# A change to a kernel

A Trainium2 kernel in raw Bass. Each change is traced through the code before it is run; then its result is given, and at the end why.

## The inputs

The reference program's inputs, by name, type and shape:

~~~text
x: float32 [128, 64, 256]
adj: float32 [64, 64]
L0_gnn_Wg0: float32 [256, 256]
L0_gnn_bg0: float32 [256]
L0_gnn_Wg1: float32 [256, 256]
L0_gnn_bg1: float32 [256]
L0_gnn_Wih: float32 [4, 1024, 256]
L0_gnn_Whh: float32 [4, 1024, 256]
L0_gnn_bih: float32 [4, 1024]
L0_gnn_bhh: float32 [4, 1024]
L1_gnn_W1: float32 [512, 256]
L1_gnn_b1: float32 [512]
L1_gnn_g1: float32 [512]
L1_gnn_be1: float32 [512]
L1_gnn_W2: float32 [256, 512]
L1_gnn_b2: float32 [256]
L1_gnn_g2: float32 [256]
L1_gnn_be2: float32 [256]
L2_gnn_W_lin: float32 [256, 256]
L2_gnn_W_val: float32 [256, 256]
L2_gnn_a: float32 [4, 64]
L2_gnn_W_out: float32 [256, 256]
L2_gnn_src: int32 [512]
L2_gnn_dst: int32 [512]
L3_gnn_W1: float32 [256, 128]
L3_gnn_b1: float32 [128]
L3_gnn_W2: float32 [128, 256]
L3_gnn_b2: float32 [256]
~~~

## The kernel

This version passes the check below. Parts that the changes do not touch are left out, as marked.

~~~python
import concourse.bass as bass
from concourse import mybir
from contextlib import ExitStack
F32 = mybir.dt.float32
F32R = mybir.dt.float32r
ALU = mybir.AluOpType
ACT = mybir.ActivationFunctionType
AX = mybir.AxisListType
P = 128
N = 64
D = 256
HALF = N // 2
# ... lines 13 to 15 left out
        self.eng, self.sem, self.n = eng, sem, 0
    def at(self, count):
        self.n = count
    def after(self, instruction):
        instruction.then_inc(self.sem, 1)
        self.n = self.n + 1
        self.eng.wait_ge(self.sem, self.n)
def constants(nc, sem, ctx, adj, adj_t):
    def sb(name, shape):
        return ctx.enter_context(nc.sbuf_tensor(name, shape, F32))
    c = dict(ident=sb("ident", [P, P]), ones=sb("ones", [P, P]), below=sb("below", [N, N]),
             sub=sb("sub", [N, N]), sup=sb("sup", [N, N]), far=sb("far", [N, N]),
             adj_t2=sb("adj_t2", [P, P]), adj2=sb("adj2", [P, P]),
             basis2=sb("basis2", [P, P]), basis_t2=sb("basis_t2", [P, P]))
# ... lines 30 to 61 left out
        def sb(name, shape):
            return ctx.enter_context(nc.sbuf_tensor(name, shape, F32))
        def ps(name, shape):
            return ctx.enter_context(nc.psum_tensor(name, shape, F32))
        ident, ones = c["ident"], c["ones"]
        I, ONE = ident[0:N, 0:N], ones[0:N, :]
# ... lines 68 to 70 left out
        x, root = sb("x", [N, 16]), sb("root", [N, 1])
# ... lines 72 to 81 left out
        terms, norms, norm_root, diag, v_row, reflector, ah, ah_copied, hah = (sem("hh_" + n) for n in (
            "terms", "norms", "root", "diag", "v_row", "reflector", "ah", "ah_copied", "hah"))
# ... lines 84 to 247 left out
                    s.after(v.tensor_copy(c["basis2"][h, h], pa[h, 0:N]))
                    s.after(v.tensor_copy(c["basis_t2"][h, h], pd[h, 0:N]))
# ... lines 250 to 285 left out
GROUP = 512
GROUPS = ROWS // GROUP
TILES = GROUP // P
C = D // P
SKIP = 4
GATES = 4 * D
def skewed(eng, total, depth, step):
    for it in range(depth + 1):
        step(it, [s for s in range(depth + 1) if 0 <= it - s < total])
    with eng.Fori(depth + 1, total) as it:
        step(it, list(range(depth + 1)))
    for it in range(total, total + depth):
        step(it, [s for s in range(depth + 1) if 0 <= it - s < total])
def group_of(t, g):
    return t[:, g] if isinstance(g, int) else t[:, bass.ds(g, 1)].rearrange("p g a b -> p (g a) b")
def product(t, out, left, right, start, stop):
    t.matmul(out, left[0], right[0], start=start, stop=False)
    t.matmul(out, left[1], right[0], start=False, stop=False)
    return t.matmul(out, left[0], right[1], start=False, stop=stop)
def graph_layers(nc, sem, c, hT, x, wg0, bg0, wg1, bg1):
    with ExitStack() as ctx:
        def sb(name, shape, dt=F32):
            return ctx.enter_context(nc.sbuf_tensor(name, shape, dt))
        def two(name, shape):
            return sb(name + "_hi", shape, F32R), sb(name + "_lo", shape, F32R)
# ... lines 311 to 317 left out
        xs, ax, h1, pj = two("xs", [P, TILES, D]), two("ax", [P, C, GROUP]), two("h1", [P, C, GROUP]), two("pj", [P, TILES, D])
# ... lines 319 to 322 left out
        xh, xl, m1, axh, axl, p1, h1h, h1l, p2, pjh, pjl, m2, out = (sem("g_" + n) for n in (
            "x_hi", "x_lo", "mix1", "ax_hi", "ax_lo", "project1", "h1_hi", "h1_lo", "project2",
            "pj_hi", "pj_lo", "mix2", "hT"))
# ... lines 326 to 439 left out
def lstm_layers(nc, sem, c, hT, wih, whh, bias):
    with ExitStack() as ctx:
        def sb(name, shape, dt=F32):
            return ctx.enter_context(nc.sbuf_tensor(name, shape, dt))
        def two(name, shape):
            return sb(name + "_hi", shape, F32R), sb(name + "_lo", shape, F32R)
# ... lines 446 to 448 left out
        xs = [two(f"l_x{i}", [P, C, GROUP]) for i in range(2)]
        xf, zero = sb("l_xf", [P, C, GROUP]), sb("l_zero", [P, 1])
        hs = [two(f"l_h{i}", [P, C, GROUP]) for i in range(2)]
        gates, hid = sb("l_gates", [P, C, 4, GROUP]), sb("l_hid", [P, C, GROUP])
# ... lines 453 to 455 left out
        x_hi, x_lo, gate_mm, early, gates_read, cl, tc, hd, h_hi, h_lo, ig, x_row, zeroed = (sem("l_" + n) for n in (
            "x_hi", "x_lo", "gate_mm", "ifg_done", "gates_read", "cell", "tanh_cell", "hidden", "h_hi", "h_lo", "ig", "x_row", "zeroed"))
# ... lines 458 to 461 left out
        def loops(eng, body, before=None):
# ... lines 463 to 483 left out
        with nc.Block() as block:
# ... lines 485 to 578 left out
            def _(dve):
# ... lines 580 to 583 left out
                def body(p, bg, nw, group, first, step, gate, split):
                    n = bg * nw
                    for k in range(p):
                        for j in range(2):
                            unit = (step + k) * 2 + j
                            i_, f_, g_, o_ = (gates[:, j, q, 0:n] for q in range(4))
                            ce, hi = cell[:, j, 0:n], hid[:, j, 0:n]
# ... lines 591 to 613 left out
def steady(i, value):
    return not isinstance(i, int) or value > 0
def split_const(nc, sem, name, pairs):
    hi, lo = sem(name + "_hi"), sem(name + "_lo")
    with nc.Block() as block:
        @block.scalar
        def _(act):
            for src, h, _ in pairs:
# ... lines 622 to 631 stand in the diff
        def sb(n, shape):
# ... lines 633 to 641 stand in the diff
    if steady(g, g):
        dve.wait_ge(nm.out, g)
    v.tensor_tensor(nm.s[:, :, :], psum, nm.res[:, :, :] if res is None else res, ALU.add).then_inc(nm.summed, 1)
    dve.wait_ge(nm.summed, g + 1)
    for r in range(TILES):
        i = v.bn_stats(nm.stats[:, r, :], nm.s[:, r, :])
    i.then_inc(nm.stat, 1)
    dve.wait_ge(nm.stat, g + 1)
    even, odd = nm.stats[:, :, 0:3], nm.stats[:, :, 3:6]
    v.tensor_tensor(nm.tmp[:, 0, :], even[:, :, 1], odd[:, :, 1], ALU.add)
    v.tensor_tensor(nm.tmp[:, 1, :], even[:, :, 1], odd[:, :, 1], ALU.subtract)
    v.tensor_tensor(nm.tmp[:, 2, :], even[:, :, 2], odd[:, :, 2], ALU.add).then_inc(nm.halves, 1)
    dve.wait_ge(nm.halves, g + 1)
    v.tensor_scalar(nm.mv[:, :, 0], nm.tmp[:, 0, :], 0.5, None, ALU.mult)
    v.scalar_tensor_tensor(nm.tmp[:, 3, :], nm.tmp[:, 1, :], 0.25, nm.tmp[:, 1, :], ALU.mult, ALU.mult).then_inc(nm.squared, 1)
    dve.wait_ge(nm.squared, g + 1)
    v.scalar_tensor_tensor(nm.mv[:, :, 1], nm.tmp[:, 2, :], 1.0 / D, nm.tmp[:, 3, :], ALU.mult, ALU.add).then_inc(nm.var, 1)
# ... lines 659 to 671 stand in the diff
def gcn_matrix(nc, sem, c, out):
    with ExitStack() as ctx:
        def sb(name, shape):
            return ctx.enter_context(nc.sbuf_tensor(name, shape, F32))
        a1, tmp, z = sb("gm_a1", [P, P]), sb("gm_tmp", [P, P]), sb("gm_z", [P, 8])
        row = ctx.enter_context(nc.psum_tensor("gm_row", [P, P], F32))
        work, degree, root, scaled, rowed = (sem("gm_" + n) for n in ("chain", "degree", "root", "scaled", "row"))
# ... lines 679 to 692 left out
                v.tensor_scalar(tmp[:, :], c["ident"][:, :], z[:, 5:6], None, ALU.mult).then_inc(scaled, 1)
# ... lines 694 to 703 left out
                nc.tensor.matmul(row[:, :], c["ones"][:, :], tmp[:, :], start=True, stop=True).then_inc(rowed, 1)
# ... lines 705 to 711 left out
def transpose_group(t, out_ps, src, ident, back=False):
    for r in range(TILES):
        for ch in range(C):
            rows, chans = slice(r * P, (r + 1) * P), slice(ch * P, (ch + 1) * P)
            if back:
                i = t.transpose(out_ps[:, ch, rows], src[:, r, chans], ident)
            else:
                i = t.transpose(out_ps[:, r, chans], src[:, ch, rows], ident)
    return i
def norm_into_layer1(nc, sem, c, hT, hidB, x, x1, w1t, b1, par1, mat):
    with ExitStack() as ctx:
        def sb(name, shape, dt=F32):
            return ctx.enter_context(nc.sbuf_tensor(name, shape, dt))
        def two(name, shape):
            return sb(name + "_hi", shape, F32R), sb(name + "_lo", shape, F32R)
        nm = Norm(nc, ctx, sem, "n1")
        w_raw, w, A = sb("w1_raw", [P, C, HID]), two("w1", [P, C, HID]), two("ahat", [P, P])
        hS, ys, ax = sb("hS", [P, C, GROUP]), two("y1", [P, TILES, D]), two("ax1", [P, C, GROUP])
        stats = sb("bn1_stats", [P, HC, GROUPS, 6])
        win = sem("w1_in")
# ... lines 732 to 742 left out
        ps_tr = ctx.enter_context(nc.psum_tensor("n1_tr", [P, TILES, D], F32))
        ps_mix = ctx.enter_context(nc.psum_tensor("n1_mix", [P, C, GROUP], F32))
        ps_hid = ctx.enter_context(nc.psum_tensor("n1_hid", [P, HC, GROUP], F32))
        copied, tr, yh, yl, mix, axh, axl, proj, hid, bn, stored = (sem("n1_" + n) for n in (
            "copied", "transposed", "y_hi", "y_lo", "mix", "ax_hi", "ax_lo", "project", "hidden", "bn", "stored"))
        xv, x1v = (z.rearrange("(g t p) d -> g p t d", p=P, t=TILES) for z in (x, x1))
        with nc.Block() as block:
            @block.sync
            def _(sp):
                for g in range(GROUPS + 1):
                    if g < GROUPS:
                        if g:
                            sp.wait_ge(nm.summed, g)
                        sp.dma_start(nm.res[:, :, :], xv[g]).then_inc(nm.res_in, 16)
                    if g:
                        sp.wait_ge(nm.out, g)
                        sp.dma_start(x1v[g - 1], nm.y[:, :, :]).then_inc(stored, 16)
                sp.wait_ge(stored, 16 * GROUPS)
            @block.scalar
# ... lines 762 to 812 stand in the diff
                i.then_inc(bn, 1)
                dve.wait_ge(bn, GROUPS + 1)
            @block.tensor
# ... lines 816 to 842 stand in the diff
        chain, ready, root = (sem(f"{name}_{n}") for n in ("chain", "eps_set", "root"))
        with nc.Block() as block:
            @block.vector
            def _(dve):
                v = nc.vector
                s = Seq(dve, chain)
                v.memset(eps[:, :], Norm.EPS).then_inc(ready, 1)
# ... lines 850 to 857 stand in the diff
                act.wait_ge(ready, 1)
                nc.scalar.activation(par[:, :, 8], par[:, :, 4], ACT.Sqrt, bias=eps[:, 0:1]).then_inc(root, 1)
def layer1_output(nc, sem, c, hT, hidB, w2t, b2, par1, par2):
    with ExitStack() as ctx:
        def sb(name, shape, dt=F32):
            return ctx.enter_context(nc.sbuf_tensor(name, shape, dt))
        def two(name, shape):
            return sb(name + "_hi", shape, F32R), sb(name + "_lo", shape, F32R)
        w_raw, w, f, flat = sb("w2_raw", [P, HC, D]), two("w2", [P, HC, D]), two("act1", [P, HC, GROUP]), sb("act1_f", [P, HC, GROUP])
        stats = sb("bn2_stats", [P, C, GROUPS, 6])
        win = sem("w2_in")
        with nc.Block() as block:
            @block.sync
            def _(sp):
                sp.dma_start(w_raw[:, :, :], w2t.rearrange("(c p) n -> p c n", p=P)).then_inc(win, 16)
# ... lines 873 to 879 stand in the diff
            def _(act):
                a = nc.scalar
                def fill(g):
                    for m in range(HC):
                        src = group_of(hT if m < C else hidB, g)[:, m % C]
                        if steady(g, g):
                            act.wait_ge(used, g * HC - HC + m + 1)
                        a.activation(f[0][:, m], src, ACT.Relu, bias=par1[:, m, 7:8], scale=par1[:, m, 6:7]).then_inc(fh, 1)
# ... lines 888 to 894 stand in the diff
                        fill(it)
                    if 1 in stages:
                        drain(it - 1)
                skewed(act, GROUPS, 1, step)
            @block.vector
            def _(dve):
                v = nc.vector
                def step(it, stages):
                    if 0 in stages:
                        if steady(it, it):
                            dve.wait_ge(fl, it * HC)
                        for m in range(HC):
                            src = group_of(hT if m < C else hidB, it)[:, m % C]
                            i = v.tensor_scalar(flat[:, m], src, par1[:, m, 6:7], par1[:, m, 7:8], ALU.mult, ALU.add)
                            i.then_inc(scaled, 1)
                        for m in range(HC):
                            dve.wait_ge(scaled, it * HC + m + 1)
                            dve.wait_ge(fh, it * HC + m + 1)
                            v.scalar_tensor_tensor(f[1][:, m], flat[:, m], 0.0, f[0][:, m].bitcast(F32), ALU.max, ALU.subtract).then_inc(fl, 1)
                    if 1 in stages:
                        g = it - 1
# ... lines 916 to 922 stand in the diff
                for m in range(C):
                    i = v.bn_aggr(par2[:, m, 3:5], stats[:, m, :, :].rearrange("p a b -> p (a b)"))
                i.then_inc(bn, 1)
                dve.wait_ge(bn, GROUPS + 1)
            @block.tensor
            def _(pe):
                t = nc.tensor
                def step(g, stages):
# ... lines 931 to 942 stand in the diff
E = 512
EC = E // P
HEADS = 4
DH = D // HEADS
SLOPE = 0.2
BIG = 1e30
def edge_matrices(nc, sem, ctx, c, src_col, dst_col, src_row):
    def out(name, shape, dt=F32):
        return ctx.enter_context(nc.sbuf_tensor(name, shape, dt))
# ... lines 952 to 955 left out
    with ExitStack() as inner:
        def sb(name, shape, dt=F32):
            return inner.enter_context(nc.sbuf_tensor(name, shape, dt))
# ... lines 959 to 963 left out
        by_node, prod, runs, eps = sb("e_by_node", [N, 2, E]), sb("e_prod", [N, E]), sb("e_runs", [P, E]), sb("e_eps", [P, 1])
        ps = [inner.enter_context(nc.psum_tensor(f"e_ps{i}", [P, E], F32)) for i in range(8)]
# ... lines 966 to 1047 left out
def norm_into_projections(nc, sem, c, hT, xq, x1, x2, wq_t, wv_t, par2):
    with ExitStack() as ctx:
        def sb(name, shape, dt=F32):
            return ctx.enter_context(nc.sbuf_tensor(name, shape, dt))
        def two(name, shape):
            return sb(name + "_hi", shape, F32R), sb(name + "_lo", shape, F32R)
        nm = Norm(nc, ctx, sem, "n2")
        w_raw, w = sb("wqv_raw", [P, 2, C, D]), two("wqv", [P, 2, C, D])
        oS, xt = sb("oS", [P, C, GROUP]), two("x2t", [P, C, GROUP])
        win = sem("wqv_in")
# ... lines 1058 to 1068 left out
        ps_tr = ctx.enter_context(nc.psum_tensor("n2_tr", [P, TILES, D], F32))
        ps_t2 = ctx.enter_context(nc.psum_tensor("n2_t2", [P, C, GROUP], F32))
        ps_q = ctx.enter_context(nc.psum_tensor("n2_q", [P, TILES, D], F32))
        ps_v = ctx.enter_context(nc.psum_tensor("n2_v", [P, TILES, D], F32))
        scaled, tr, tr2, xh, xl, proj, qd, vd, stored = (sem("n2_" + n) for n in (
            "scaled", "transposed", "transposed_back", "xt_hi", "xt_lo", "project", "xq", "xv", "stored"))
        x1v, x2v = (z.rearrange("(g t p) d -> g p t d", p=P, t=TILES) for z in (x1, x2))
        def tiles_of(z, g):
            return group_of(z, g).rearrange("p c (h d) -> p (c h) d", d=D)
        with nc.Block() as block:
            @block.sync
            def _(sp):
                for g in range(GROUPS + 1):
                    if g < GROUPS:
                        if g:
                            sp.wait_ge(nm.summed, g)
                        sp.dma_start(nm.res[:, :, :], x1v[g]).then_inc(nm.res_in, 16)
                    if g:
                        sp.wait_ge(nm.out, g)
                        sp.dma_start(x2v[g - 1], nm.y[:, :, :]).then_inc(stored, 16)
                sp.wait_ge(stored, 16 * GROUPS)
            @block.scalar
# ... lines 1091 to 1144 stand in the diff
                            pe.wait_ge(vd, g)
                        for r in range(TILES):
                            s = slice(r * P, (r + 1) * P)
                            for n, dst in enumerate((ps_q, ps_v)):
                                for k in range(C):
# ... lines 1150 to 1160 stand in the diff
SLOTS = PER_Q // 4
def edge_scores(nc, sem, c, m, xq, arow, acol, scores):
    with ExitStack() as ctx:
        def sb(name, shape, dt=F32):
            return ctx.enter_context(nc.sbuf_tensor(name, shape, dt))
        ac, apad, ab = sb("acol", [P, C]), sb("apad", [P, C, SLOTS * 32 + 4]), sb("a_all", [P, D])
        stack = [[sb(f"stack{i}{n}", [P, D], F32R) for n in range(2)] for i in range(2)]
        relu = [sb(f"relu{i}", [P, C, E]) for i in range(8)]
# ... lines 1169 to 1171 left out
        load, zero, placed, relu_act, relu_dve, sh, sl, gat, dot, done, prods, nodes = (sem("sc_" + n) for n in (
# ... lines 1173 to 1291 left out
        work, diff, exped, wt, tr, hi, lo = (sem("sm_" + n) for n in ("chain", "diff", "exp", "weights", "transposed", "hi", "lo"))
# ... lines 1293 to 1328 left out
                        i = nc.tensor.transpose(ps[:, k, q * P:(q + 1) * P], tops[:, q, k * P:(k + 1) * P], c["ident"][:, :])
# ... lines 1330 to 1334 left out
        built, summed, even, odd = (sem("nw_" + n) for n in ("pair", "summed", "even", "odd"))
# ... lines 1336 to 1384 left out
def attention_output(nc, sem, c, hT, wd, x2, wo_t):
    with ExitStack() as ctx:
        def sb(name, shape, dt=F32):
            return ctx.enter_context(nc.sbuf_tensor(name, shape, dt))
        def two(name, shape):
            return sb(name + "_hi", shape, F32R), sb(name + "_lo", shape, F32R)
        nm = Norm(nc, ctx, sem, "n3")
        w_raw, w = sb("wo_raw", [P, C, D]), two("wo", [P, C, D])
        wst, vst, yt = sb("wst", [P, TILES, HEADS, N]), sb("vst", [P, TILES, D]), two("yt", [P, C, GROUP])
        win = sem("wo_in")
# ... lines 1395 to 1405 left out
        ps_o = ctx.enter_context(nc.psum_tensor("n3_ps_o", [P, TILES, D], F32))
        ws, vs, ym, yh, yl, proj = (sem("n3_" + n) for n in ("weights", "values", "y", "y_hi", "y_lo", "project"))
        x2v = x2.rearrange("(g t p) d -> g p t d", p=P, t=TILES)
        def tiles_of(z, g):
            return group_of(z, g).rearrange("p c (h d) -> p (c h) d", d=D)
# ... lines 1411 to 1415 left out
        with nc.Block() as block:
# ... lines 1417 to 1423 left out
            def _(act):
                a = nc.scalar
                def step(it, stages):
                    if 0 in stages:
                        if steady(it, it):
                            act.wait_ge(ym, it)
                        for r in range(TILES):
                            i = a.activation(wst[:, r].rearrange("p h n -> p n h"), tile_weights(it, r), ACT.Copy)
                        i.then_inc(ws, 1)
                    if 1 in stages:
                        norm_root(a, act, nm, it - 1)
# ... lines 1435 to 1441 stand in the diff
                def step(it, stages):
                    if 0 in stages:
                        if steady(it, it):
                            dve.wait_ge(ym, it)
                        v.tensor_copy(vst[:, :, :], tiles_of(hT, it)).then_inc(vs, 1)
                    if 1 in stages:
                        g = it - 1
                        dve.wait_ge(proj, g + 1)
                        norm_sum(v, dve, nm, ps_o[:, :, :], g)
                    if 0 in stages:
                        dve.wait_ge(yh, it + 1)
# ... lines 1453 to 1461 stand in the diff
                def step(it, stages):
                    if 0 in stages:
                        pe.wait_ge(ws, it + 1)
                        pe.wait_ge(vs, it + 1)
                    if 1 in stages:
                        g = it - 1
                        pe.wait_ge(yl, g + 1)
# ... lines 1469 to 1475 left out
                    if 0 in stages:
                        for r in range(TILES):
                            for h in range(HEADS):
                                for par in range(2):
                                    k, o = slice(par * N, (par + 1) * N), (h % 2) * DH
                                    i = t.matmul(ps_y[o:o + DH, par, h // 2, r],
                                                 vst[k, r, h * DH:(h + 1) * DH], wst[k, r, h], start=True, stop=True,
                                                 tile_position=(par * N, o))
                        i.then_inc(ym, 1)
                skewed(pe, GROUPS, 1, step)
def spectral_layer(nc, sem, c, hT, w1, b1, w2, b2, out):
    with ExitStack() as ctx:
        def sb(name, shape, dt=F32):
            return ctx.enter_context(nc.sbuf_tensor(name, shape, dt))
# ... lines 1490 to 1498 stand in the diff
            def _(sp):
# ... lines 1500 to 1519 stand in the diff
        with nc.Block() as block:
            @block.sync
            def _(sp):
                for g in range(GROUPS):
                    sp.wait_ge(nm.out, g + 1)
                    sp.dma_start(ov[g], nm.y[:, :, :]).then_inc(stored, 16)
                sp.wait_ge(stored, 16 * GROUPS)
            @block.scalar
# ... lines 1528 to 1549 stand in the diff
                skewed(act, GROUPS, 3, step)
            @block.vector
            def _(dve):
                v = nc.vector
                def step(it, stages):
# ... lines 1555 to 1589 stand in the diff
                        for k in range(C):
                            i = product(t, ps_h[:, :], (w1s[0][:, k], w1s[1][:, k]), (ax[0][:, k], ax[1][:, k]), k == 0, k == C - 1)
                        i.then_inc(p1, 1)
# ... lines 1593 to 1614 stand in the diff
    def stage(function, *args):
        own = []
        def sem(name):
            own.append(nc.alloc_semaphore(name))
            return own[-1]
# ... lines 1620 to 1623 left out
    with ctx:
        def sb(name, shape):
            return ctx.enter_context(nc.sbuf_tensor(name, shape, F32))
        c = stage(constants, ctx, a["adj"], a["adj_t"])
        x1, x2 = (nc.dram_tensor(n, [ROWS, D], F32, kind="Internal").ap() for n in ("x1", "x2"))
        par1, par2, mat = sb("par1", [P, HC, 10]), sb("par2", [P, C, 10]), sb("ahat_t2", [P, P])
        hT = sb("hT", [P, GROUPS, C, GROUP])
# ... lines 1631 to 1634 left out
        with ExitStack() as wide:
            hidB = wide.enter_context(nc.sbuf_tensor("hidB", [P, GROUPS, C, GROUP], F32))
# ... lines 1637 to 1645 left out
            with (nc.sbuf_tensor("attn_hi", [P, EC, QUARTS * P], F32R) as attn_hi,
                  nc.sbuf_tensor("attn_lo", [P, EC, QUARTS * P], F32R) as attn_lo):
# ... lines 1648 to 1666 left out
        bias=np.stack([g["bih"].reshape(-1, P), g["bhh"].reshape(-1, P)]).transpose(2, 0, 1),
# ... lines 1668 to 1680 left out
~~~

## The check

Each version is built for the chip and then run in the instruction-level simulator with its race detector on. The run must end, and the outputs must be finite and agree with the reference within bounds. A version can fail by a data race, a semaphore race, a deadlock, NaN or inf, wrong values, a read of memory that it has not written, or a refusal by the build. The simulator fills memory that was never written with NaN and refuses most reads of bytes that still belong to an earlier tile.

## Change 1, to the kernel above

~~~diff
--- before.py
+++ after.py
@@ -622,10 +622,11 @@
                 nc.scalar.activation(h, src, ACT.Copy).then_inc(hi, 1)
         @block.vector
         def _(dve):
-            for n, (src, h, l) in enumerate(pairs):
-                dve.wait_ge(hi, n + 1)
-                nc.vector.tensor_tensor(l, src, h.bitcast(F32), ALU.subtract).then_inc(lo, 1)
-            dve.wait_ge(lo, len(pairs))
+            dve.wait_ge(hi, len(pairs))
+            for src, h, l in pairs:
+                if l is not None:
+                    nc.vector.tensor_tensor(l, src, h.bitcast(F32), ALU.subtract).then_inc(lo, 1)
+            dve.wait_ge(lo, sum(l is not None for _, _, l in pairs))
 class Norm:
     EPS = 1e-5
     def __init__(self, nc, ctx, sem, name):
@@ -633,9 +634,9 @@
             return ctx.enter_context(nc.sbuf_tensor(f"{name}_{n}", shape, F32))
         self.res, self.s, self.y = sb("res", [P, TILES, D]), sb("s", [P, TILES, D]), sb("y", [P, TILES, D])
         self.stats, self.mv, self.tmp = sb("stats", [P, TILES, 6]), sb("mv", [P, TILES, 2]), sb("tmp", [P, 4, TILES])
-        self.sd, self.rstd, self.eps = sb("sd", [P, TILES]), sb("rstd", [P, TILES]), sb("eps", [P, 1])
-        self.res_in, self.summed, self.stat, self.var, self.root, self.inv, self.out, self.set, self.halves, self.squared = (
-            sem(f"{name}_{n}") for n in ("res_in", "summed", "stat", "var", "root", "inv", "out", "eps_set", "halves", "squared"))
+        self.sd, self.rstd, self.shift, self.eps = sb("sd", [P, TILES]), sb("rstd", [P, TILES]), sb("shift", [P, TILES]), sb("eps", [P, 1])
+        self.res_in, self.summed, self.stat, self.var, self.root, self.inv, self.shifted, self.out, self.set, self.halves, self.squared = (
+            sem(f"{name}_{n}") for n in ("res_in", "summed", "stat", "var", "root", "inv", "shift", "out", "eps_set", "halves", "squared"))
 def norm_sum(v, dve, nm, psum, g, res=None):
     if res is None:
         dve.wait_ge(nm.res_in, (g + 1) * 16)
@@ -659,13 +660,16 @@
 def norm_root(a, act, nm, g):
     act.wait_ge(nm.var, g + 1)
     a.activation(nm.sd[:, :], nm.mv[:, :, 1], ACT.Sqrt, bias=nm.eps[:, 0:1]).then_inc(nm.root, 1)
-def norm_scale(v, dve, nm, g, out=None):
-    out = nm.y[:, :, :] if out is None else out
+def norm_inverse(v, dve, nm, g):
     dve.wait_ge(nm.root, g + 1)
     v.reciprocal(nm.rstd[:, :], nm.sd[:, :]).then_inc(nm.inv, 1)
     dve.wait_ge(nm.inv, g + 1)
+    v.scalar_tensor_tensor(nm.shift[:, :], nm.mv[:, :, 0], -1.0, nm.rstd[:, :], ALU.mult, ALU.mult).then_inc(nm.shifted, 1)
+def norm_scale(a, act, nm, g, out=None):
+    out = nm.y[:, :, :] if out is None else out
+    act.wait_ge(nm.shifted, g + 1)
     for r in range(TILES):
-        i = v.tensor_scalar(out[:, r, :], nm.s[:, r, :], nm.mv[:, r, 0:1], nm.rstd[:, r:r + 1], ALU.subtract, ALU.mult)
+        i = a.activation(out[:, r, :], nm.s[:, r, :], ACT.Identity, bias=nm.shift[:, r:r + 1], scale=nm.rstd[:, r:r + 1])
     i.then_inc(nm.out, 1)
 HID = 2 * D
 HC = HID // P
@@ -762,51 +766,59 @@
             def _(act):
                 a = nc.scalar
                 def step(it, stages):
+                    if 2 in stages:
+                        g = it - 2
+                        a.activation(ys[0][:, :, :], nm.y[:, :, :], ACT.Copy).then_inc(yh, 1)
+                    if 1 in stages:
+                        norm_root(a, act, nm, it - 1)
                     if 0 in stages:
                         if steady(it, it):
                             act.wait_ge(tr, it)
                         a.activation(hS[:, :, :], group_of(hT, it), ACT.Copy).then_inc(copied, 1)
-                    if 2 in stages:
-                        g = it - 2
+                    if 1 in stages:
+                        g = it - 1
+                        if steady(g, g):
+                            act.wait_ge(yl, g)
+                            act.wait_ge(stored, g * 16)
+                        norm_scale(a, act, nm, g)
+                    if 3 in stages:
+                        g = it - 3
                         act.wait_ge(proj, g + 1)
                         for m in range(HC):
                             dst = group_of(hT if m < C else hidB, g)[:, m % C]
                             i = a.activation(dst, ps_hid[:, m], ACT.Identity, bias=par1[:, m, 0:1])
                         i.then_inc(hid, 1)
-                    if 1 in stages:
-                        g = it - 1
+                    if 2 in stages:
+                        g = it - 2
                         act.wait_ge(mix, g + 1)
                         a.activation(ax[0][:, :, :], ps_mix[:, :, :], ACT.Copy).then_inc(axh, 1)
-                    if 0 in stages:
-                        norm_root(a, act, nm, it)
-                        act.wait_ge(nm.out, it + 1)
-                        a.activation(ys[0][:, :, :], nm.y[:, :, :], ACT.Copy).then_inc(yh, 1)
-                skewed(act, GROUPS, 2, step)
+                    if 1 in stages:
+                        act.wait_ge(nm.out, it)
+                skewed(act, GROUPS, 3, step)
             @block.vector
             def _(dve):
                 v = nc.vector
                 def step(it, stages):
-                    if 0 in stages:
-                        dve.wait_ge(tr, it + 1)
-                        norm_sum(v, dve, nm, ps_tr[:, :, :], it)
                     if 2 in stages:
-                        g = it - 2
+                        dve.wait_ge(yh, it - 1)
+                        v.tensor_tensor(ys[1][:, :, :], nm.y[:, :, :], ys[0][:, :, :].bitcast(F32), ALU.subtract).then_inc(yl, 1)
+                    if 1 in stages:
+                        g = it - 1
+                        dve.wait_ge(tr, g + 1)
+                        norm_sum(v, dve, nm, ps_tr[:, :, :], g)
+                        norm_inverse(v, dve, nm, g)
+                    if 3 in stages:
+                        g = it - 3
                         dve.wait_ge(hid, g + 1)
                         for m in range(HC):
                             dst = stats[:, m, g, :] if isinstance(g, int) else stats[:, m, bass.ds(g, 1), :].rearrange("p a b -> p (a b)")
-                            i = v.bn_stats(dst, ps_hid[:, m])
+                            i = v.bn_stats(dst, group_of(hT if m < C else hidB, g)[:, m % C])
                         i.then_inc(bn, 1)
-                    if 1 in stages:
-                        g = it - 1
+                    if 2 in stages:
+                        g = it - 2
                         dve.wait_ge(axh, g + 1)
                         v.tensor_tensor(ax[1][:, :, :], ps_mix[:, :, :], ax[0][:, :, :].bitcast(F32), ALU.subtract).then_inc(axl, 1)
-                    if 0 in stages:
-                        if steady(it, it):
-                            dve.wait_ge(stored, it * 16)
-                        norm_scale(v, dve, nm, it)
-                        dve.wait_ge(yh, it + 1)
-                        v.tensor_tensor(ys[1][:, :, :], nm.y[:, :, :], ys[0][:, :, :].bitcast(F32), ALU.subtract).then_inc(yl, 1)
-                skewed(dve, GROUPS, 2, step)
+                skewed(dve, GROUPS, 3, step)
                 dve.wait_ge(bn, GROUPS)
                 for m in range(HC):
                     i = v.bn_aggr(par1[:, m, 3:5], stats[:, m, :, :].rearrange("p a b -> p (a b)"))
@@ -816,27 +828,27 @@
             def _(pe):
                 t = nc.tensor
                 def step(it, stages):
-                    if 0 in stages:
-                        pe.wait_ge(copied, it + 1)
-                        if steady(it, it):
-                            pe.wait_ge(nm.summed, it)
+                    if 1 in stages:
+                        g = it - 1
+                        pe.wait_ge(copied, g + 1)
+                        if steady(g, g):
+                            pe.wait_ge(nm.summed, g)
                         transpose_group(t, ps_tr, hS, c["ident"][:, :]).then_inc(tr, 1)
-                    if 2 in stages:
-                        g = it - 2
+                    if 3 in stages:
+                        g = it - 3
                         pe.wait_ge(axl, g + 1)
                         if steady(g, g):
-                            pe.wait_ge(bn, g)
+                            pe.wait_ge(hid, g)
                         for m in range(HC):
                             s = slice(m * P, (m + 1) * P)
                             for k in range(C):
                                 i = product(t, ps_hid[:, m], (w[0][:, k, s], w[1][:, k, s]), (ax[0][:, k], ax[1][:, k]),
                                             k == 0, k == C - 1)
                         i.then_inc(proj, 1)
-                    if 1 in stages:
-                        g = it - 1
-                        pe.wait_ge(yl, g + 1)
+                    if 2 in stages:
+                        pe.wait_ge(yl, it - 1)
                         mix_tiles(t, ps_mix, ys, A).then_inc(mix, 1)
-                skewed(pe, GROUPS, 2, step)
+                skewed(pe, GROUPS, 3, step)
 def batch_norm_params(nc, sem, name, par, chunks):
     with ExitStack() as ctx:
         eps = ctx.enter_context(nc.sbuf_tensor(name + "_eps", [P, 1], F32))
@@ -850,8 +862,7 @@
                 dve.wait_ge(root, 1)
                 s.after(v.reciprocal(par[:, :, 5], par[:, :, 8]))
                 s.after(v.tensor_tensor(par[:, :, 6], par[:, :, 5], par[:, :, 1], ALU.mult))
-                s.after(v.tensor_tensor(par[:, :, 9], par[:, :, 3], par[:, :, 0], ALU.add))
-                s.after(v.tensor_tensor(par[:, :, 5], par[:, :, 9], par[:, :, 6], ALU.mult))
+                s.after(v.tensor_tensor(par[:, :, 5], par[:, :, 3], par[:, :, 6], ALU.mult))
                 s.after(v.tensor_tensor(par[:, :, 7], par[:, :, 2], par[:, :, 5], ALU.subtract))
             @block.scalar
             def _(act):
@@ -873,7 +884,7 @@
                 sp.dma_start(par2[:, :, 0:3], b2).then_inc(win, 16)
                 sp.wait_ge(win, 32)
         split_const(nc, sem, "s2", [(w_raw[:, :, :], w[0][:, :, :], w[1][:, :, :])])
-        ps_out = ctx.enter_context(nc.psum_tensor("o1_out", [P, 2, C, GROUP], F32))
+        ps_out = ctx.enter_context(nc.psum_tensor("o1_out", [P, C, GROUP], F32))
         fh, fl, used, out, bn, scaled = (sem("o1_" + n) for n in ("f_hi", "f_lo", "chunk_used", "out", "bn", "scaled"))
         with nc.Block() as block:
             @block.scalar
@@ -888,7 +899,7 @@
                 def drain(g):
                     act.wait_ge(used, (g + 1) * HC)
                     for m in range(C):
-                        i = a.activation(group_of(hT, g)[:, m], ps_out[:, 0, m], ACT.Identity, bias=par2[:, m, 0:1])
+                        i = a.activation(group_of(hT, g)[:, m], ps_out[:, m], ACT.Identity, bias=par2[:, m, 0:1])
                     i.then_inc(out, 1)
                 def step(it, stages):
                     if 0 in stages:
@@ -916,7 +927,7 @@
                         dve.wait_ge(out, g + 1)
                         for m in range(C):
                             dst = stats[:, m, g, :] if isinstance(g, int) else stats[:, m, bass.ds(g, 1), :].rearrange("p a b -> p (a b)")
-                            i = v.bn_stats(dst, ps_out[:, 0, m])
+                            i = v.bn_stats(dst, group_of(hT, g)[:, m])
                         i.then_inc(bn, 1)
                 skewed(dve, GROUPS, 1, step)
                 dve.wait_ge(bn, GROUPS)
@@ -931,12 +942,12 @@
                     if 0 not in stages:
                         return
                     if steady(g, g):
-                        pe.wait_ge(bn, g)
+                        pe.wait_ge(out, g)
                     for k in range(HC):
                         pe.wait_ge(fl, g * HC + k + 1)
                         for m in range(C):
                             s = slice(m * P, (m + 1) * P)
-                            i = product(t, ps_out[:, 0, m], (w[0][:, k, s], w[1][:, k, s]), (f[0][:, k], f[1][:, k]),
+                            i = product(t, ps_out[:, m], (w[0][:, k, s], w[1][:, k, s]), (f[0][:, k], f[1][:, k]),
                                         k == 0, k == HC - 1)
                         i.then_inc(used, 1)
                 skewed(pe, GROUPS, 1, step)
@@ -1091,54 +1102,67 @@
             def _(act):
                 a = nc.scalar
                 def step(it, stages):
+                    if 1 in stages:
+                        norm_root(a, act, nm, it - 1)
                     if 0 in stages:
                         if steady(it, it):
                             act.wait_ge(tr, it)
                         for m in range(C):
                             i = a.activation(oS[:, m], group_of(hT, it)[:, m], ACT.Identity, bias=par2[:, m, 7:8], scale=par2[:, m, 6:7])
                         i.then_inc(scaled, 1)
+                    if 1 in stages:
+                        g = it - 1
+                        if steady(g, g):
+                            act.wait_ge(tr2, g)
+                            act.wait_ge(stored, g * 16)
+                        norm_scale(a, act, nm, g)
+                    if 3 in stages:
+                        act.wait_ge(proj, it - 2)
                     if 2 in stages:
                         g = it - 2
-                        act.wait_ge(proj, g + 1)
-                        a.activation(tiles_of(xq, g), ps_q[:, :, :], ACT.Copy).then_inc(qd, 1)
-                    if 1 in stages:
-                        g = it - 1
                         act.wait_ge(tr2, g + 1)
                         a.activation(xt[0][:, :, :], ps_t2[:, :, :], ACT.Copy).then_inc(xh, 1)
-                    if 0 in stages:
-                        norm_root(a, act, nm, it)
-                skewed(act, GROUPS, 2, step)
+                    if 3 in stages:
+                        a.activation(tiles_of(xq, it - 3), ps_q[:, :, :], ACT.Copy).then_inc(qd, 1)
+                skewed(act, GROUPS, 3, step)
+                act.wait_ge(qd, GROUPS)
             @block.vector
             def _(dve):
                 v = nc.vector
                 def step(it, stages):
-                    if 0 in stages:
-                        dve.wait_ge(tr, it + 1)
-                        norm_sum(v, dve, nm, ps_tr[:, :, :], it)
+                    if 1 in stages:
+                        g = it - 1
+                        dve.wait_ge(tr, g + 1)
+                        norm_sum(v, dve, nm, ps_tr[:, :, :], g)
+                        norm_inverse(v, dve, nm, g)
                     if 2 in stages:
                         g = it - 2
+                        dve.wait_ge(xh, g + 1)
+                        v.tensor_tensor(xt[1][:, :, :], ps_t2[:, :, :], xt[0][:, :, :].bitcast(F32), ALU.subtract).then_inc(xl, 1)
+                    if 3 in stages:
+                        g = it - 3
                         dve.wait_ge(proj, g + 1)
                         v.tensor_copy(tiles_of(hT, g), ps_v[:, :, :]).then_inc(vd, 1)
-                    if 1 in stages:
-                        g = it - 1
-                        dve.wait_ge(xh, g + 1)
-                        v.tensor_tensor(xt[1][:, :, :], ps_t2[:, :, :], xt[0][:, :, :].bitcast(F32), ALU.subtract).then_inc(xl, 1)
-                    if 0 in stages:
-                        if steady(it, it):
-                            dve.wait_ge(stored, it * 16)
-                        norm_scale(v, dve, nm, it)
-                skewed(dve, GROUPS, 2, step)
+                skewed(dve, GROUPS, 3, step)
+                dve.wait_ge(vd, GROUPS)
             @block.tensor
             def _(pe):
                 t = nc.tensor
                 def step(it, stages):
-                    if 0 in stages:
-                        pe.wait_ge(scaled, it + 1)
-                        if steady(it, it):
-                            pe.wait_ge(nm.summed, it)
+                    if 1 in stages:
+                        g = it - 1
+                        pe.wait_ge(scaled, g + 1)
+                        if steady(g, g):
+                            pe.wait_ge(nm.summed, g)
                         transpose_group(t, ps_tr, oS, c["ident"][:, :]).then_inc(tr, 1)
                     if 2 in stages:
                         g = it - 2
+                        pe.wait_ge(nm.out, g + 1)
+                        if steady(g, g):
+                            pe.wait_ge(xl, g)
+                        transpose_group(t, ps_t2, nm.y, c["ident"][:, :], back=True).then_inc(tr2, 1)
+                    if 3 in stages:
+                        g = it - 3
                         pe.wait_ge(xl, g + 1)
                         if steady(g, g):
                             pe.wait_ge(qd, g)
@@ -1150,11 +1174,7 @@
                                     i = product(t, dst[:, r], (xt[0][:, k, s], xt[1][:, k, s]),
                                                 (w[0][:, n, k], w[1][:, n, k]), k == 0, k == C - 1)
                         i.then_inc(proj, 1)
-                    if 1 in stages:
-                        g = it - 1
-                        pe.wait_ge(nm.out, g + 1)
-                        transpose_group(t, ps_t2, nm.y, c["ident"][:, :], back=True).then_inc(tr2, 1)
-                skewed(pe, GROUPS, 2, step)
+                skewed(pe, GROUPS, 3, step)
 QUARTS = 4
 PER_Q = B // QUARTS
 TILE_Q = PER_Q // 2
@@ -1435,7 +1455,10 @@
                     if 0 in stages:
                         act.wait_ge(ym, it + 1)
                         a.activation(yt_by_node[0], by_node, ACT.Copy).then_inc(yh, 1)
+                    if 1 in stages:
+                        norm_scale(a, act, nm, it - 1, tiles_of(hT, it - 1))
                 skewed(act, GROUPS, 1, step)
+                act.wait_ge(nm.out, GROUPS)
             @block.vector
             def _(dve):
                 v = nc.vector
@@ -1453,9 +1476,8 @@
                         v.tensor_tensor(yt_by_node[1], by_node, yt_by_node[0].bitcast(F32), ALU.subtract).then_inc(yl, 1)
                     if 1 in stages:
                         g = it - 1
-                        norm_scale(v, dve, nm, g, tiles_of(hT, g))
+                        norm_inverse(v, dve, nm, g)
                 skewed(dve, GROUPS, 1, step)
-                dve.wait_ge(nm.out, GROUPS)
             @block.tensor
             def _(pe):
                 t = nc.tensor
@@ -1490,9 +1512,10 @@
         def two(name, shape):
             return sb(name + "_hi", shape, F32R), sb(name + "_lo", shape, F32R)
         nm = Norm(nc, ctx, sem, "n4")
-        w1r, w2r, b1c, b2b = sb("sw1_raw", [P, C, P]), sb("sw2_raw", [P, D]), sb("sb1", [P, 1]), sb("sb2", [P, D])
+        w1r, w2r, b1c = sb("sw1_raw", [P, C, P]), sb("sw2_raw", [P, D]), sb("sb1", [P, 1])
+        b2r, b2h, b2s, ones = sb("sb2_raw", [N, D]), sb("sb2_high", [1, D], F32R), sb("sb2", [N, D], F32R), sb("s_ones", [N, P], F32R)
         w1s, w2s, U, UT = two("sw1", [P, C, P]), two("sw2", [P, D]), two("U", [P, P]), two("UT", [P, P])
-        xs, ax, r1, hs, o, os_ = two("sx", [P, TILES, D]), two("sax", [P, C, GROUP]), sb("sr", [P, GROUP]), two("sh", [P, GROUP]), sb("so", [P, TILES, D]), two("sos", [P, TILES, D])
+        xs, ax, r1, hs, os_ = two("sx", [P, TILES, D]), two("sax", [P, C, GROUP]), sb("sr", [P, GROUP]), two("sh", [P, GROUP]), two("sos", [P, TILES, D])
         win = sem("s_in")
         with nc.Block() as block:
             @block.sync
@@ -1500,20 +1523,22 @@
                 sp.dma_start(w1r[:, :, :], w1.rearrange("(c p) n -> p c n", p=P)).then_inc(win, 16)
                 sp.dma_start(w2r[:, :], w2).then_inc(win, 16)
                 sp.dma_start(b1c[:, :], b1).then_inc(win, 16)
-                sp.dma_start(b2b[:, :], b2.to_broadcast([P, D])).then_inc(win, 16)
+                sp.wait_ge(nm.set, 2)
+                sp.dma_start(b2r[0:1, :], b2).then_inc(win, 16)
                 sp.wait_ge(win, 64)
             @block.gpsimd
             def _(pool):
                 pool.memset(nm.eps[:, :], nm.EPS).then_inc(nm.set, 1)
-                pool.wait_ge(nm.set, 1)
+                pool.memset(b2r[:, :], 0.0).then_inc(nm.set, 1)
+                pool.wait_ge(nm.set, 2)
         split_const(nc, sem, "s5", [(w1r[:, :, :], w1s[0][:, :, :], w1s[1][:, :, :]), (w2r[:, :], w2s[0][:, :], w2s[1][:, :]),
-                                    (c["basis2"][:, :], U[0][:, :], U[1][:, :]), (c["basis_t2"][:, :], UT[0][:, :], UT[1][:, :])])
+                                    (b2r[:, :], b2s[:, :], None), (b2r[0:1, :], b2h[:, :], b2s[32:33, :]), (c["ones"][0:N, :], ones[:, :], None), (c["basis2"][:, :], U[0][:, :], U[1][:, :]), (c["basis_t2"][:, :], UT[0][:, :], UT[1][:, :])])
         ps_mix = ctx.enter_context(nc.psum_tensor("s_mix", [P, C, GROUP], F32))
         ps_h = ctx.enter_context(nc.psum_tensor("s_h", [P, GROUP], F32))
         ps_o = ctx.enter_context(nc.psum_tensor("s_o", [P, TILES, D], F32))
         ps_b = ctx.enter_context(nc.psum_tensor("s_back", [P, TILES, D], F32))
-        xh, xl, mix, axh, axl, p1, hh, r1d, hl, p2, od, oh, ol, back, stored = (sem("s_" + n) for n in (
-            "x_hi", "x_lo", "mix", "ax_hi", "ax_lo", "project1", "h_hi", "relu", "h_lo", "project2", "o", "o_hi", "o_lo", "back", "stored"))
+        xh, xl, mix, axh, axl, p1, hh, r1d, hl, p2, oh, ol, back, stored = (sem("s_" + n) for n in (
+            "x_hi", "x_lo", "mix", "ax_hi", "ax_lo", "project1", "h_hi", "relu", "h_lo", "project2", "o_hi", "o_lo", "back", "stored"))
         ov = out.rearrange("(g t p) d -> g p t d", p=P, t=TILES)
         def tiles_of(z, g):
             return group_of(z, g).rearrange("p c (h d) -> p (c h) d", d=D)
@@ -1528,22 +1553,25 @@
             def _(act):
                 a = nc.scalar
                 def step(it, stages):
-                    if 2 in stages:
-                        g = it - 2
-                        act.wait_ge(od, g + 1)
-                        if steady(g, g):
-                            act.wait_ge(back, g)
-                        a.activation(os_[0][:, :, :], o[:, :, :], ACT.Copy).then_inc(oh, 1)
-                    if 1 in stages:
-                        g = it - 1
-                        act.wait_ge(p1, g + 1)
-                        a.activation(hs[0][:, :], ps_h[:, :], ACT.Relu, bias=b1c[:, 0:1]).then_inc(hh, 1)
                     if 0 in stages:
                         if steady(it, it):
                             act.wait_ge(mix, it)
                         a.activation(xs[0][:, :, :], tiles_of(hT, it), ACT.Copy).then_inc(xh, 1)
+                    if 2 in stages:
+                        g = it - 2
+                        act.wait_ge(p2, g + 1)
+                        a.activation(os_[0][:, :, :], ps_o[:, :, :], ACT.Copy).then_inc(oh, 1)
                     if 3 in stages:
                         norm_root(a, act, nm, it - 3)
+                    if 1 in stages:
+                        g = it - 1
+                        act.wait_ge(p1, g + 1)
+                        a.activation(hs[0][:, :], ps_h[:, :], ACT.Relu, bias=b1c[:, 0:1]).then_inc(hh, 1)
+                    if 3 in stages:
+                        g = it - 3
+                        if steady(g, g):
+                            act.wait_ge(stored, g * 16)
+                        norm_scale(a, act, nm, g)
                     if 0 in stages:
                         act.wait_ge(mix, it + 1)
                         a.activation(ax[0][:, :, :], ps_mix[:, :, :], ACT.Copy).then_inc(axh, 1)
@@ -1555,35 +1583,47 @@
                     if 0 in stages:
                         dve.wait_ge(xh, it + 1)
                         v.tensor_tensor(xs[1][:, :, :], tiles_of(hT, it), xs[0][:, :, :].bitcast(F32), ALU.subtract).then_inc(xl, 1)
-                    if 2 in stages:
-                        g = it - 2
-                        dve.wait_ge(oh, g + 1)
-                        v.tensor_tensor(os_[1][:, :, :], o[:, :, :], os_[0][:, :, :].bitcast(F32), ALU.subtract).then_inc(ol, 1)
                     if 3 in stages:
                         g = it - 3
                         dve.wait_ge(back, g + 1)
                         norm_sum(v, dve, nm, ps_b[:, :, :], g, tiles_of(hT, g))
+                    if 2 in stages:
+                        g = it - 2
+                        dve.wait_ge(oh, g + 1)
+                        v.tensor_tensor(os_[1][:, :, :], ps_o[:, :, :], os_[0][:, :, :].bitcast(F32), ALU.subtract).then_inc(ol, 1)
+                    if 3 in stages:
+                        norm_inverse(v, dve, nm, it - 3)
                     if 1 in stages:
                         g = it - 1
                         dve.wait_ge(hh, g + 1)
                         v.tensor_scalar(r1[:, :], ps_h[:, :], b1c[:, 0:1], 0.0, ALU.add, ALU.max).then_inc(r1d, 1)
                         dve.wait_ge(r1d, g + 1)
                         v.tensor_tensor(hs[1][:, :], r1[:, :], hs[0][:, :].bitcast(F32), ALU.subtract).then_inc(hl, 1)
-                        dve.wait_ge(p2, g + 1)
-                        v.tensor_tensor(o[:, :, :], ps_o[:, :, :], b2b[:, :].unsqueeze(1).to_broadcast([P, TILES, D]), ALU.add).then_inc(od, 1)
                     if 0 in stages:
                         dve.wait_ge(axh, it + 1)
                         v.tensor_tensor(ax[1][:, :, :], ps_mix[:, :, :], ax[0][:, :, :].bitcast(F32), ALU.subtract).then_inc(axl, 1)
-                    if 3 in stages:
-                        g = it - 3
-                        if steady(g, g):
-                            dve.wait_ge(stored, g * 16)
-                        norm_scale(v, dve, nm, g)
                 skewed(dve, GROUPS, 3, step)
             @block.tensor
             def _(pe):
                 t = nc.tensor
                 def step(it, stages):
+                    if 3 in stages:
+                        g = it - 3
+                        pe.wait_ge(ol, g + 1)
+                        if steady(g, g):
+                            pe.wait_ge(nm.summed, g)
+                        for r in range(0, TILES, 2):
+                            i = product(t, ps_b[:, r:r + 2, :], (UT[0][:, :], UT[1][:, :]),
+                                        (os_[0][:, r:r + 2, :], os_[1][:, r:r + 2, :]), True, True)
+                        i.then_inc(back, 1)
+                    if 2 in stages:
+                        g = it - 2
+                        pe.wait_ge(hl, g + 1)
+                        for r in range(TILES):
+                            s = slice(r * P, (r + 1) * P)
+                            product(t, ps_o[:, r], (hs[0][:, s], hs[1][:, s]), (w2s[0][:, :], w2s[1][:, :]), True, False)
+                            i = t.matmul(ps_o[:, r], ones[:, :], b2s[:, :], start=False, stop=True)
+                        i.then_inc(p2, 1)
                     if 1 in stages:
                         g = it - 1
                         pe.wait_ge(axl, g + 1)
@@ -1593,22 +1633,6 @@
                     if 0 in stages:
                         pe.wait_ge(xl, it + 1)
                         mix_tiles(t, ps_mix, xs, U).then_inc(mix, 1)
-                    if 2 in stages:
-                        g = it - 2
-                        pe.wait_ge(ol, g + 1)
-                        if steady(g, g):
-                            pe.wait_ge(nm.summed, g)
-                        for r in range(0, TILES, 2):
-                            i = product(t, ps_b[:, r:r + 2, :], (UT[0][:, :], UT[1][:, :]),
-                                        (os_[0][:, r:r + 2, :], os_[1][:, r:r + 2, :]), True, True)
-                        i.then_inc(back, 1)
-                    if 1 in stages:
-                        g = it - 1
-                        pe.wait_ge(hl, g + 1)
-                        for r in range(TILES):
-                            s = slice(r * P, (r + 1) * P)
-                            i = product(t, ps_o[:, r], (hs[0][:, s], hs[1][:, s]), (w2s[0][:, :], w2s[1][:, :]), True, True)
-                        i.then_inc(p2, 1)
                 skewed(pe, GROUPS, 3, step)
 def network(nc, a, out):
     ctx = ExitStack()
~~~

### Trace

1. The hunks in order.
 - split_const: one wait for all `hi`; the low part is optional.
 - Norm: adds `shift` and semaphore `shifted`. `norm_scale` moves to ScalarE; `norm_inverse` stays on VectorE.
 - norm_into_layer1: depth 3 on all three engines; `bn_stats` reads hT/hidB instead of ps_hid.
 - batch_norm_params: drops the bias add.
 - layer1_output: ps_out shrinks to [P, C, GROUP]; stats read hT; PE waits on `out`.
 - norm_into_projections: depth 3, with final waits on `qd` and `vd`.
 - attention_output: scale on ScalarE, written into hT.
 - spectral_layer: bias by a matmul with `ones` and `b2s`; `o` and `od` go; PE order changed.

2. split_const. `dve.wait_ge(hi, len(pairs))` comes after every ScalarE copy. In s5 there are 7 pairs, 5 with a low part, so `lo` ends at 5 and the wait asks for 5. The pair `(b2r[0:1, :], b2h[:, :], b2s[32:33, :])` writes row 32 of b2s on VectorE; the pair before has ScalarE write all of b2s, increment 3 of `hi`. VectorE passes at `hi` = 7, so both are ordered, provided the increments come one per copy in queue order. The single-wait form closes this write-after-write.

3. b2s contents: b2r is memset to 0 over 64 partitions, then row 0 gets b2. The DMA waits for `nm.set` 2; Pool's two memsets each add one on the same engine. Is an intermediate wait needed? Only the value 2 is waited on, so no. b2s row 0 = high(b2), row 32 = b2 - high(b2), the rest 0. ones is [64, 128] of 1. The product adds high + low = b2 to each output row. Row 32 is a quadrant start. The low subtraction has `src` and `h` both starting at partition 0 and the output at 32; the two inputs share a quadrant, so the Vector hang condition is not met. Is the output partition shift legal? The inputs' and output's start partitions are separate in the Trainium skill's "VectorE: DVE Perf Modes" held model. `c["ones"][0:N, :]` is [64, 128] against `ones[:, :]` [64, 128]. Shapes agree.

4. Is b2s a legal F32R operand? It is declared F32R, with ScalarE writing it as F32R. Low parts are written by `tensor_tensor` into F32R tensors elsewhere. K = 64 for this matmul and 128 for the product; `ones` as stationary is [64, 128] giving M = 128, moving [64, 256], output [128, 256]. The accumulation group opens with `start=True` in product and ends with `stop=True`. ps_o[:, r] is 1 KiB; two r share a bank. For r = 1, `start` clears the bank's bits, but r = 0 has finished its group, so data stays. Values close.

5. PSUM in spectral: s_mix 2 banks, s_h 1, s_o 2, s_back 2, total 7. layer1_output falls to 2. norm_into_layer1: 2+2+4 = 8 (HC = 4, 2 KiB each). norm_into_projections: 2+2+2+2 = 8. All fit.

6. norm_into_layer1, deadlock question. it=0: ACT copies group 0 into hS, `copied` 1. it=1: ACT does norm_root(0), waiting `var` 1. PE stage 1 waits `copied` 1, transposes, `tr` 1. DVE waits `tr` 1, sums, `var` 1. ACT root 1; DVE inverse, shifted 1. ACT at stage 0, it=1, waits `tr` 1, copies group 1, then scales: y for group 0, `out` 1, then waits `out` 1 (it=1). it=2: ACT stage 2 copies y to ys[0], `yh` 1; then norm_root(1) needs `var` 2. DVE stage 2 waits `yh` it-1 = 1, writes `yl` 1, then waits `tr` 2. PE at it=2: stage 1 first, `copied` 2 (met) and `summed` 1 (met), transpose, `tr` 2. PE then stage 2 waits `yl` 1, mixes, `mix` 1. ACT scales group 1 after `yl` 1 and `stored` 16, then waits `mix` 1, copies ax[0], `axh` 1; DVE `axl` 1. it=3: ACT copies y(1) to ys[0].

7. Is ys[0] overwritten while mix(0) reads it? ACT waited `mix` 1 at it=2. ys[1] is overwritten by DVE at it=3 behind `yh` 2, which ACT issues after `mix` 1. The chain closes. ax[0] at it=3 against project(0): ACT stage 3 waits `proj` 1 before stage 2. ax[1] follows `axh` 2. ps_mix rewritten by mix(1) at it=3: PE has waited `axl` 1 in stage 3, and axl follows axh. ps_hid rewritten at it=4 behind `hid` 1, and the statistics no longer read it.

8. The statistics read hT group g after `hid` g+1. ACT read group it of hT at stage 0 earlier, group it-3 is written at stage 3; stage 0 copied that group three iterations before, and `tr` waits cover it. Nothing writes group g again in this block. In the final drain GROUPS covers `bn`. nm.s: norm_sum(g) rewrites s while norm_scale(g-1) may read it; norm_sum opens with `wait_ge(nm.out, g)`, printed. Is rstd or mv overwritten early? Both come after that wait too. shift likewise. sd: norm_root(g) rewrites after `var` g+1, after inverse(g-1) in DVE queue order with `inv` waited. mv[:, :, 0] is written before `squared` is waited on? Its write carries no increment, but a later instruction on the same engine increments `squared` and VectorE is strict FIFO; the removed scale read it likewise.

9. The DMA of y: sp waits `out` g; ACT rewrite waits `stored` g*16. With one outstanding store at a time, since the next store waits for `out` g+1, which follows `stored` g*16, the count is exact. res: DMA waits summed. Does the steady `act.wait_ge(nm.out, it)` add a race? At it=1 it asks for 1, met by own scale. In it=GROUPS it asks GROUPS. Good.

10. BatchNorm: the statistics now include the bias, since hT holds ps + bias. The mean is par 3 directly; shift = beta - mean*scale. It agrees with the removed add. The same holds for par2 with bn2 read from hT. In layer1_output, fill reads hT group g+1 while drain writes g; drain waits `used`. DVE reads hT[g] for flat before `fl`, which precedes `used`. Closed. PE waits `out` g before group g.

11. Projections at it=3: ACT norm_root(2) needs tr 3; PE stage 1 first, `scaled` 3 issued at it=2. ACT scale(2) waits `tr2` 2, from PE it=3 stage 2: waits `nm.out` 2 and `xl` 1, both from it=2. ACT then waits `proj` 1; PE stage 3 waits `xl` 1. Then `tr2` 2 is met, xt[0] rewritten after `proj` 1; xl follows xh. ps_q: PE at it=4 waits `qd` 1 and `vd` 1. tiles_of(hT, 0) written at stage 3 long after its reading. ps_t2 rewritten at it=3 after `xl` 1. PE order leaves no cycle.

12. Attention: ACT it=1: stage 0 wst, stage 1 norm_root(0), copy yt, scale(0) into hT group 0. DVE read hT group 0 for vst at it=0 and incremented `vs`; PE's ym and then yh, proj, sum follow it. Does DVE at it=2 in norm_sum wait for `out` 1? It was issued at ACT's it=1. ACT at it=1 waits `shifted` 1 from DVE, which first waits `yh` 2, issued earlier. No cycle.

13. Spectral at it=3, PE: stage 3 waits `ol` 1; stage 2 waits `hl` 2; stage 1 `axl` 3; stage 0 `xl` 4. ol 1 is produced in iteration it=2: ACT oh(0) waits `p2` 1, PE stage 2 it=2, which waits `hl` 1 from it=1. hl: ACT it=1 hh waits `p1` 1, PE it=1 `axl` 1 from it=0. DVE it=3: xs, back 1, `oh` 2, inverse, `hh` 3, `axh` 4. ACT it=3: xs, `p2` 2, root, `p1` 3, scale, `mix` 4. Each is met in order. os_[0](1) at it=3 against back(0): ACT waits only `p2` 2, and PE issued back(0) before p2(1); matmuls complete in order. hs[0] at it=2 rewritten after `p1` 2, issued after p2(0). ps_h at it=2: `axl` 2 follows DVE's hl 1. ps_o rewritten at it=3 behind `ol` 1. ax[0] at it waits mix, issued after p1 of the previous group. ps_b waits summed.

14. Residual read tiles_of(hT, g) in stage 3 is unchanged and nothing writes hT here. Space: b2b and `o` (1 KiB + 4 KiB) leave; b2r, b2h, b2s, ones (3.5 KiB) come. `eps`: ACT reads it after the block. b2h is [1, D], used only as a high copy for the subtraction, written first.

15. Forecast: no fault survives. The riskiest new access is the ScalarE write of os_[0] over back(g-1)'s operand, closed by `act.wait_ge(p2, g + 1)` with PE's in-order matmuls; next is row 32 of b2s, closed by `dve.wait_ge(hi, len(pairs))`. The version is expected to pass.

Verdict before the run: it passes the check (chance of passing: 77 in 100).

### Result

The version passed the check.

## Why change 1 passed

A near version failed with a data race:

~~~text
RaceCondition: Single-core race (core 0)
WRITE(sb2) without proper synchronization with prior op WRITE(sb2) which is Activation instruction #1742, but this WRITE is only synchronized with Activation instructions through #1739.
Prior Instruction I-10748 : ACT Activation out=[dt.float32r@sb2_set:[[256, 64], [1, 256]]] in=[dt.float32@sb2_raw_set:[[256, 64], [1, 256]], 0, 1, 0] func=ActivationFunctionType.Copy  update:S[s5_hi]++1
Current Instruction I-10749 : ACT Activation out=[dt.float32r@sb2_set:[[256, 1], [1, 256]]] in=[dt.float32@sb2_raw_set:[[256, 1], [1, 256]], 0, 1, 0] func=ActivationFunctionType.Copy  update:S[s5_hi]++1
~~~

From that version to this one:

~~~diff
--- before.py
+++ after.py
@@ -1514,5 +1514,5 @@
         nm = Norm(nc, ctx, sem, "n4")
         w1r, w2r, b1c = sb("sw1_raw", [P, C, P]), sb("sw2_raw", [P, D]), sb("sb1", [P, 1])
-        b2r, b2s, ones = sb("sb2_raw", [N, D]), sb("sb2", [N, D], F32R), sb("s_ones", [N, P], F32R)
+        b2r, b2h, b2s, ones = sb("sb2_raw", [N, D]), sb("sb2_high", [1, D], F32R), sb("sb2", [N, D], F32R), sb("s_ones", [N, P], F32R)
         w1s, w2s, U, UT = two("sw1", [P, C, P]), two("sw2", [P, D]), two("U", [P, P]), two("UT", [P, P])
         xs, ax, r1, hs, os_ = two("sx", [P, TILES, D]), two("sax", [P, C, GROUP]), sb("sr", [P, GROUP]), two("sh", [P, GROUP]), two("sos", [P, TILES, D])
@@ -1533,5 +1533,5 @@
                 pool.wait_ge(nm.set, 2)
         split_const(nc, sem, "s5", [(w1r[:, :, :], w1s[0][:, :, :], w1s[1][:, :, :]), (w2r[:, :], w2s[0][:, :], w2s[1][:, :]),
-                                    (b2r[:, :], b2s[:, :], None), (b2r[0:1, :], b2s[0:1, :], b2s[32:33, :]), (c["ones"][0:N, :], ones[:, :], None), (c["basis2"][:, :], U[0][:, :], U[1][:, :]), (c["basis_t2"][:, :], UT[0][:, :], UT[1][:, :])])
+                                    (b2r[:, :], b2s[:, :], None), (b2r[0:1, :], b2h[:, :], b2s[32:33, :]), (c["ones"][0:N, :], ones[:, :], None), (c["basis2"][:, :], U[0][:, :], U[1][:, :]), (c["basis_t2"][:, :], UT[0][:, :], UT[1][:, :])])
         ps_mix = ctx.enter_context(nc.psum_tensor("s_mix", [P, C, GROUP], F32))
         ps_h = ctx.enter_context(nc.psum_tensor("s_h", [P, GROUP], F32))
~~~

The easiest place to break is the bias split in s5. Row 0 of b2 needs a high copy so that VectorE can form the low part into `b2s[32:33, :]`, while `b2s` itself is filled by the preceding pair `(b2r[:, :], b2s[:, :], None)`.

The near version sent the high copy to `b2s[0:1, :]`. Its message names the pair: an Activation write of 64 partitions of `sb2`, then an Activation write of 1 partition, with ScalarE synchronized only through #1739 while the prior write is #1742. The printed copy only increments `hi`, so both writes touched row 0 unordered. The rule comes from the message: two ScalarE writes of the same bytes need synchronization, and order in one queue did not satisfy the checker.

This version writes `b2h[:, :]`, so the two copies share no written bytes. The other overlap, ScalarE's fill of all of `b2s` and VectorE's write of row 32, is ordered by `dve.wait_ge(hi, len(pairs))`, which asks for 7.

In the near version both copies took row 0 from the same source with the same `ACT.Copy`, so likely the bytes would match on a chip; not run. The Trainium skill's PSUM page calls ScalarE's queue strict FIFO, but that does not clear the report.

The trace in hindsight. Step 2 closed the ScalarE to VectorE overlap in `b2s` with the right counts, 7 pairs and 5 low parts. Step 14 recorded `b2h` as "used only as a high copy for the subtraction", yet no step asked whether two ScalarE copies overlap in row 0. That is the point on which the near version failed, so the reasons are nearly complete but miss the purpose of the separate tensor. The pass settles for the checker the doubts in steps 3 and 4: an output starting at partition 32 and the F32R operands of the bias matmul. Step 2's proviso that increments come "one per copy in queue order" is met by the printed ScalarE loop, whose one copy per pair ends in `.then_inc(hi, 1)`.

To carry over. When a list of constant copies gains an entry whose destination lies inside an earlier entry's destination, check every overlapping pair of writes, including two by the same engine, for a wait or an explicit drain between them or for separate memory.
